# A change to a kernel

A Trainium2 kernel in raw Bass. Each change is traced through the code before it is run; then its result is given, and at the end why.

## The inputs

The reference program's inputs, by name, type and shape:

~~~text
x: float32 [8, 512, 256]
cond_1024: float32 [8, 256]
L0_cond_router_W: float32 [512, 8]
L0_cond_router_bias: float32 [8]
L0_cond_w1: float32 [256, 512]
L0_cond_w3: float32 [256, 512]
L0_cond_w2: float32 [512, 256]
L0_cond_W1e: float32 [8, 256, 256]
L0_cond_W2e: float32 [8, 256, 256]
L1_cond_Wxz: float32 [256, 256]
L1_cond_bxz: float32 [256]
L1_cond_Whz: float32 [256, 256]
L1_cond_bhz: float32 [256]
L1_cond_Wxr: float32 [256, 256]
L1_cond_bxr: float32 [256]
L1_cond_Whr: float32 [256, 256]
L1_cond_bhr: float32 [256]
L1_cond_Wxh: float32 [256, 256]
L1_cond_bxh: float32 [256]
L1_cond_Whh: float32 [256, 256]
L1_cond_bhh: float32 [256]
L1_cond_Whq: float32 [256, 256]
L1_cond_bhq: float32 [256]
~~~

## The kernel

This version passes the check below. Parts that the changes do not touch are left out, as marked.

~~~python
import concourse.bass as bass
from concourse import mybir
from contextlib import ExitStack
def moe_then_gru(nc, x, cond, router_w, router_b, w1, w3, w2, we1, we2,
                 wxz, bxz, whz, bhz, wxr, bxr, whr, bhr, wxh, bxh, whh, bhh, whq, bhq, out):
    F32 = mybir.dt.float32
    ALU = mybir.AluOpType
    ACT = mybir.ActivationFunctionType
    AX = mybir.AxisListType
    B, T, C = x.shape
    P = 128
    TS = P // B
    NT = T // TS
    KC = C // P
    HS = w1.shape[1]
    NE = we1.shape[0]
    HE = we1.shape[2]
    NSH = HS // P
    NUP = NSH + NE
    NDN = 1 + NE
    NG = 4
    GW = C // NG
    Q = 32
    NI = GW // Q
    GATES = 3
    RW = GATES * GW
    TOP_K = 2
    SHARE = 1.0 / (1 + TOP_K)
    HALF = TS // 2
    ctx = ExitStack()
    with ctx:
        def sb(name, shape):
            return ctx.enter_context(nc.sbuf_tensor(name, shape, F32))
        def sem(name):
            return ctx.enter_context(nc.semaphore(name))
        x_all = sb("x_all", [P, NT, C])
        xT_all = sb("xT_all", [P, NT, KC, P])
        cond_tok = sb("cond_tok", [P, C])
        condT = sb("condT", [P, KC, P])
        rw_sb = sb("rw_sb", [P, 2 * KC, NE])
        rbias = sb("rbias", [P, NE])
        w1_sb = sb("w1_sb", [P, KC, HS])
        w3_sb = sb("w3_sb", [P, KC, HS])
        w2_sb = sb("w2_sb", [P, NSH, C])
        we1_sb = sb("we1_sb", [P, NE, KC, HE])
        we2_sb = sb("we2_sb", [P, NE, HE // P, C])
        raw = [sb(f"raw{i}", [P, KC, C]) for i in range(7)]
        ordered = {r: sb(f"ordered{r}", [P, KC, C]) for r in (1, 3, 5, 6)}
# ... lines 49 to 51 left out
        bias_x = sb("bias_x", [P, NG, GATES, GW])
        bias_h = sb("bias_h", [P, NG, GATES, GW])
        bias_q = sb("bias_q", [P, C])
        ident = sb("ident", [P, P])
        zeros = sb("zeros", [P, P])
        rank = sb("rank", [P, NE])
        logits = sb("logits", [P, NT, NE])
        rbase = sb("rbase", [P, NE])
        score = sb("score", [P, NT, NE])
        sel = sb("sel", [P, NT, NE])
        hit = sb("hit", [P, NT, NE])
        first = sb("first", [P, NT, NE])
        mask = sb("mask", [P, NT, NE])
        gates_all = sb("gates_all", [P, NT, NE])
        best = sb("best", [P, NT])
        den = sb("den", [P, NT])
        rden = sb("rden", [P, NT])
        okay = sb("okay", [P, NT])
        xT_cur = sb("xT_cur", [P, KC, P])
        x_cur = sb("x_cur", [P, C])
        gates_cur = sb("gates_cur", [P, NE])
        sig = sb("sig", [P, NSH, P])
        hid = sb("hid", [P, NUP, 2 * P])
# ... lines 75 to 79 left out
        h0_rows = sb("h0_rows", [P, NI, Q])
# ... lines 81 to 89 left out
        h0T = sb("h0T", [P, NI, Q])
        hist = sb("hist", [P, TS, NI, B])
# ... lines 92 to 95 left out
        bank = [ctx.enter_context(nc.psum_tensor(f"bank{i}", [P, 512], F32)) for i in range(8)]
        r_ps, zc_ps = bank[0], bank[1]
        up_ps = bank[2:5]
        dn_ps = bank[5:7]
        misc = bank[7]
        tr_ps = bank[2:6]
        by_token = nc.dram_tensor("gate_inputs_by_token", [P, NG, RW], F32, kind="Internal").ap()
        ld_x = sem("ld_x")
        ld_router = sem("ld_router")
        ld_gru = sem("ld_gru")
        ld_bias = sem("ld_bias")
        ld_w13 = sem("ld_w13")
        ld_w2 = sem("ld_w2")
        ld_we1 = sem("ld_we1")
        ld_we2 = sem("ld_we2")
        ident0 = sem("ident0")
        ident_ready = sem("ident_ready")
        consts_ready = sem("consts_ready")
        ordered_done = sem("ordered_done")
        tr_done = sem("tr_done")
        tr_act = sem("tr_act")
        tr_dve = sem("tr_dve")
        logits_done = sem("logits_done")
        logits_ready = sem("logits_ready")
        score_ready = sem("score_ready")
        gates_ready = sem("gates_ready")
        dve_setup = sem("dve_setup")
        bias_ready = sem("bias_ready")
        xT_loaded = sem("xT_loaded")
        xg_loaded = sem("xg_loaded")
# ... lines 126 to 140 left out
        bits_set = sem("bits_set")
        seeded_r = sem("seeded_r")
        seeded_zc = sem("seeded_zc")
        hT_ready = sem("hT_ready")
# ... lines 145 to 154 left out
        cand_done = sem("cand_done")
        yst_ready = sem("yst_ready")
        y_done = sem("y_done")
        x_res_loaded = sem("x_res_loaded")
        y_bias_done = sem("y_bias_done")
        y_ready = sem("y_ready")
        out_stored = sem("out_stored")
        XG = NT * KC // 4
        WORDER = [(0, "x", 0), (2, "x", 1), (4, "x", 2), (1, "h", 0), (3, "h", 1), (5, "h", 2), (6, "q", 0)]
        WSCALE = {"x": [1.0, 1.0, 1.0], "h": [0.5, 0.5, 0.25], "q": [0.5]}
        WGROUPS = [(r, kind, gate, k) for r, kind, gate in WORDER for k in range(KC)]
        NTR = XG + 1 + len(WGROUPS)
        gru_w = [wxr, whr, wxz, whz, wxh, whh, whq]
        gate_bx = [bxr, bxz, bxh]
        gate_bh = [bhr, bhz, bhh]
        LDX, LDR, LDG = 16 * B, 16 * (2 + B), 16 * (7 + NG)
        LDB = 16 * (2 * GATES * 1 + 1)
        def evacuate(m):
            src = tr_ps[m % 4]
            if m < XG:
                n = 4 // KC
                return xT_all[:, m * n:(m + 1) * n, :, :].rearrange("p n k t -> p (n k t)"), src[:, 0:512], 1.0
            if m == XG:
                return condT[:, :, :].rearrange("p k t -> p (k t)"), src[:, 0:C], 1.0
            _, kind, gate, k = WGROUPS[m - XG - 1]
            s = WSCALE[kind][gate]
            if kind == "x":
                return wxT[:, k, :, gate, :], src[:, 0:C].rearrange("p (j n) -> p j n", j=NG), s
            if kind == "h":
                return whT[:, gate, k, :], src[:, 0:C], s
            return wqT[:, k, :], src[:, 0:C], s
        XP_STEP = 2
        Y_STEP = XP_STEP + KC * GATES
        UNITS = [~0, 0, ~1, 1, ~2, 2, ~3, 3] + list(range(NSH, NE))
        UP_MM = 2 * KC
# ... lines 190 to 207 left out
        def stages(n):
            return 0 <= n < NT, n + 2 < NT, 0 <= n + 1 < NT, 0 <= n - 1 < NT
        def iterations(eng, body):
            for n in (-2, -1, 0, 1):
                body(n, *stages(n), n + 3 < NT)
            with eng.Fori(2, NT - 3) as i:
                body(i, True, True, True, True, True)
            for n in range(NT - 3, NT + 1):
                body(n, *stages(n), n + 3 < NT)
        def above(n, least):
            return n >= least if isinstance(n, int) else True
        block = ctx.enter_context(nc.Block())
        @block.sync
        def _(sp):
            for b in range(B):
                sp.dma_start(x_all[b * TS:(b + 1) * TS, :, :],
                             x[b, :, :].rearrange("(n t) c -> t n c", t=TS)).then_inc(ld_x, 16)
            sp.dma_start(rw_sb[:, :, :], router_w.rearrange("(k p) e -> p k e", p=P)).then_inc(ld_router, 16)
            sp.dma_start(rbias[:, :], router_b.rearrange("(a e) -> a e", a=1).to_broadcast([P, NE])).then_inc(ld_router, 16)
            for b in range(B):
                sp.dma_start(cond_tok[b * TS:(b + 1) * TS, :],
                             cond[b:b + 1, :].to_broadcast([TS, C])).then_inc(ld_router, 16)
            for r in range(7):
                sp.dma_start(raw[r][:, :, :], gru_w[r].rearrange("(o p) c -> p o c", p=P)).then_inc(ld_gru, 16)
            sp.wait_ge(consts_ready, 1)
            for j in range(NG):
                sp.dma_start(h0_rows[Q * j:Q * j + B, :, :], cond[:, GW * j:GW * (j + 1)].rearrange("b (i q) -> b i q", i=NI)).then_inc(ld_gru, 16)
            sp.dma_start(w1_sb[:, :, :], w1.rearrange("(k p) h -> p k h", p=P)).then_inc(ld_w13, 16)
            sp.dma_start(w3_sb[:, :, :], w3.rearrange("(k p) h -> p k h", p=P)).then_inc(ld_w13, 16)
            sp.dma_start(we1_sb[:, :, :, :], we1.rearrange("e (k p) h -> p e k h", p=P)).then_inc(ld_we1, 16)
            sp.dma_start(w2_sb[:, :, :], w2.rearrange("(k p) c -> p k c", p=P)).then_inc(ld_w2, 16)
            sp.dma_start(we2_sb[:, :, :, :], we2.rearrange("e (k p) c -> p e k c", p=P)).then_inc(ld_we2, 16)
            for gate in range(GATES):
                for dst, src in ((bias_x, gate_bx[gate]), (bias_h, gate_bh[gate])):
                    sp.dma_start(dst[:, :, gate, :], src.rearrange("(a j n) -> a j n", a=1, j=NG)
                                 .to_broadcast([P, NG, GW])).then_inc(ld_bias, 16)
            sp.dma_start(bias_q[:, :], bhq.rearrange("(a c) -> a c", a=1).to_broadcast([P, C])).then_inc(ld_bias, 16)
            sp.wait_ge(tr_act, 1)
            sp.dma_start(xT_cur[:, :, :], xT_all[:, 0, :, :]).then_inc(xT_loaded, 16)
            def gate_rows(half, done):
                for j in range(NG):
                    src = by_token[:, j, :].rearrange("(b t) c -> b t c", b=B)[:, half * HALF:(half + 1) * HALF, :]
                    sp.dma_start(xs[Q * j:Q * j + B, half * HALF:(half + 1) * HALF, :], src).then_inc(done, 16)
            def body(n, scan, moe, proj, outs, more):
                if moe:
                    if above(n, -1):
                        sp.wait_ge(acc_done, NDN * (n + 2))
                    sp.wait_ge(gates_ready, 1)
                    sp.dma_start(x_cur[:, :], x_all[:, bass.ds(n + 2, 1), :].rearrange("p a c -> p (a c)")).then_inc(xg_loaded, 16)
                    sp.dma_start(gates_cur[:, :], gates_all[:, bass.ds(n + 2, 1), :].rearrange("p a c -> p (a c)")).then_inc(xg_loaded, 16)
                if proj:
                    sp.wait_ge(acc_done, NDN * (n + 2))
                    sp.dma_start(x_all[:, bass.ds(n + 1, 1), :].rearrange("p a c -> p (a c)"), x1_cur[:, :]).then_inc(x1_stored, 16)
                if outs:
                    if above(n, 2):
                        sp.wait_ge(y_ready, n - 1)
                    if not proj:
                        sp.wait_ge(x1_stored, 16 * n)
                    sp.dma_start(x_res[:, :], x_all[:, bass.ds(n - 1, 1), :].rearrange("p a c -> p (a c)")).then_inc(x_res_loaded, 16)
                if proj:
                    sp.wait_ge(xp_ready, GATES * (n + 2))
                    sp.dma_start(by_token, xproj[:, :, :]).then_inc(xp_stored, 16)
                    sp.wait_ge(xp_stored, 16 * (n + 2))
                    gate_rows(0, xs_first)
                if outs:
                    sp.wait_ge(y_ready, n)
                    sp.dma_start(out_tile(n - 1), y_out[:, :]).then_inc(out_stored, 16)
                if more:
                    sp.wait_ge(up_done, NUP * (n + 3))
                    sp.dma_start(xT_cur[:, :, :], xT_all[:, bass.ds(n + 3, 1), :, :].rearrange("p a k t -> p (a k) t")).then_inc(xT_loaded, 16)
                if proj:
                    if scan:
                        sp.wait_ge(seeded_zc, TS * (n + 1))
                    gate_rows(1, xs_second)
            def out_tile(n):
                return out[:, bass.ds(n * TS, TS), :]
# ... lines 284 to 286 left out
        def _(pool):
            pool.memset(h0_rows[:, :, :], 0.0).then_inc(ident0, 1)
            pool.memset(ident[:, :], 0.0).then_inc(ident0, 1)
            pool.wait_ge(ident0, 2)
            pool.affine_select(out=ident[:, :], in_=ident[:, :], compare_op=ALU.not_equal, fill=1.0, base=0,
                               pattern=[[-1, P]], channel_multiplier=1).then_inc(ident_ready, 1)
            for e in range(NE):
                pool.memset(rank[:, e:e + 1], float(NE - e)).then_inc(ident0, 1)
            pool.memset(zeros[:, :], 0.0).then_inc(ident0, 1)
            pool.memset(xs[:, :, :], 0.0).then_inc(ident0, 1)
            pool.wait_ge(ident0, 2 + NE + 2)
            pool.drain().then_inc(consts_ready, 1)
            pool.wait_ge(ld_gru, LDG)
            for r, w in ordered.items():
                for o in range(KC):
                    pool.tensor_copy(w[:, o, :].rearrange("p (i j c) -> p i j c", i=NI, j=NG),
                                     raw[r][:, o, :].rearrange("p (j i c) -> p i j c", j=NG, i=NI)).then_inc(ordered_done, 1)
        @block.scalar
        def _(act):
            for m in range(0, NTR, 2):
                act.wait_ge(tr_done, m + 1)
                dst, src, s = evacuate(m)
                act.activation(dst, src, ACT.Copy, scale=s).then_inc(tr_act, 1)
            act.wait_ge(logits_ready, 1)
            act.activation(score[:, :, :], logits[:, :, :], ACT.Sigmoid).then_inc(score_ready, 1)
            def consume_up(n, place):
                u, ps = UNITS[place], up_ps[place % len(up_ps)]
                act.wait_ge(up_done, NUP * (n + 2) + place + 1)
                if u < 0:
                    act.activation(sig[:, ~u, :], ps[:, 0:P], ACT.Tanh, scale=0.5).then_inc(sig_done, 1)
                else:
                    act.activation(hid[:, NSH + u, :], ps[:, 0:2 * P], ACT.Gelu).then_inc(gelu_ready, 1)
            def seed(n, s, ps, cols, used, done):
                if isinstance(n, int) and n == 0 and s == 0:
                    act.wait_ge(bits_set, 2)
                    act.wait_ge(consts_ready, 1)
                else:
                    act.wait_ge(used, TS * n + s)
                act.activation(ps[:, 0:cols.stop - cols.start], xs[:, s, cols], ACT.Copy).then_inc(done, 1)
            def seed_r(n, s):
                seed(n, s, r_ps, slice(0, GW), tr_ready, seeded_r)
            def seed_zc(n, s):
                seed(n, s, zc_ps, slice(GW, RW), th_ready, seeded_zc)
            def body(n, scan, moe, proj, outs, more):
                for s in range(TS):
                    after = (n, s + 1) if s + 1 < TS and scan else (n + 1, 0) if s + 1 == TS and proj else None
                    if scan:
                        act.wait_ge(r_done, TS * n + s + 1)
                        act.activation(t_r[:, :, :].rearrange("p i q -> p (i q)"), r_ps[:, 0:GW], ACT.Tanh, scale=0.5).then_inc(tr_ready, 1)
                    if after:
                        seed_r(*after)
                    if scan:
                        act.wait_ge(z_done, TS * n + s + 1)
                        act.activation(t_z[:, :, :].rearrange("p i q -> p (i q)"), zc_ps[:, 0:GW], ACT.Tanh, scale=0.5).then_inc(tz_ready, 1)
                    if outs and s == 0:
                        act.wait_ge(hT_ready, NI * (TS * n + 1))
                        if above(n, 2):
                            act.wait_ge(y_done, n - 1)
                        act.activation(yst[:, :, :].rearrange("p i (b t) -> p i b t", b=B),
                                       hist[:, :, :, :].rearrange("p t i b -> p i b t"), ACT.Copy).then_inc(yst_ready, 1)
                    if moe:
                        for u in ACT_GAP1.get(s, []):
                            consume_up(n, u)
                    if scan:
                        act.wait_ge(c_done, TS * n + s + 1)
                        act.activation(t_h[:, :, :].rearrange("p i q -> p (i q)"), zc_ps[:, GW:2 * GW], ACT.Tanh).then_inc(th_ready, 1)
                    if after:
                        seed_zc(*after)
                    if moe:
                        for u in ACT_GAP2.get(s, []):
                            consume_up(n, u)
                    if scan and s == HALF - 2:
                        act.wait_ge(xs_second, 16 * NG * (n + 1))
                    if proj and s == TS - 2:
                        act.wait_ge(xs_first, 16 * NG * (n + 2))
                    if proj and s == XP_STEP - 1:
                        act.wait_ge(x1T_done, n + 2)
                        act.activation(x1T[:, :, :].rearrange("p k t -> p (k t)"), misc[:, 0:C], ACT.Copy)\
                           .then_inc(x1T_ready, 1)
            iterations(act, body)
        @block.vector
        def _(dve):
            chain = [0]
            def link(ins):
                chain[0] += 1
                ins.then_inc(dve_setup, 1)
                dve.wait_ge(dve_setup, chain[0])
            for m in range(1, NTR, 2):
                dve.wait_ge(tr_done, m + 1)
                dst, src, s = evacuate(m)
                dve.tensor_scalar(dst, src, s, None, ALU.mult).then_inc(tr_dve, 1)
            dve.wait_ge(ld_router, LDR)
            dve.wait_ge(consts_ready, 1)
            dve.wait_ge(logits_done, 1)
            over_tiles = lambda a: a.rearrange("p (a e) -> p a e", a=1).to_broadcast([P, NT, NE])
            over_experts = lambda a: a.rearrange("p (n a) -> p n a", a=1).to_broadcast([P, NT, NE])
            link(dve.tensor_copy(rbase[:, :], misc[:, NT * NE:(NT + 1) * NE]))
            dve.tensor_tensor(logits[:, :, :], misc[:, 0:NT * NE].rearrange("p (n e) -> p n e", e=NE),
                              over_tiles(rbase[:, :]), ALU.add).then_inc(logits_ready, 1)
            dve.wait_ge(score_ready, 1)
            link(dve.tensor_tensor(sel[:, :, :], score[:, :, :], over_tiles(rbias[:, :]), ALU.add))
            for k in range(TOP_K):
                link(dve.tensor_reduce(best[:, :], sel[:, :, :], AX.X, ALU.max))
                link(dve.tensor_tensor(hit[:, :, :], sel[:, :, :], over_experts(best[:, :]), ALU.is_equal))
                link(dve.tensor_tensor(hit[:, :, :], hit[:, :, :], over_tiles(rank[:, :]), ALU.mult))
# ... lines 392 to 395 left out
                    link(dve.scalar_tensor_tensor(sel[:, :, :], first[:, :, :], -1e30, sel[:, :, :], ALU.mult, ALU.add))
                else:
                    link(dve.tensor_tensor(mask[:, :, :], mask[:, :, :], first[:, :, :], ALU.add))
            link(dve.tensor_tensor(score[:, :, :], score[:, :, :], mask[:, :, :], ALU.mult))
            link(dve.tensor_reduce(den[:, :], score[:, :, :], AX.X, ALU.add))
            link(dve.tensor_scalar(okay[:, :], den[:, :], 1e-9, None, ALU.is_gt))
            link(dve.tensor_scalar(rden[:, :], den[:, :], 1e-9, None, ALU.add))
            link(dve.reciprocal(rden[:, :], rden[:, :]))
            link(dve.scalar_tensor_tensor(rden[:, :], rden[:, :], SHARE, okay[:, :], ALU.mult, ALU.mult))
            link(dve.tensor_scalar(okay[:, :], okay[:, :], -SHARE / TOP_K, SHARE / TOP_K, ALU.mult, ALU.add))
            link(dve.tensor_tensor(score[:, :, :], score[:, :, :], over_experts(rden[:, :]), ALU.mult))
            link(dve.tensor_tensor(mask[:, :, :], mask[:, :, :], over_experts(okay[:, :]), ALU.mult))
            dve.tensor_tensor(gates_all[:, :, :], score[:, :, :], mask[:, :, :], ALU.add).then_inc(gates_ready, 1)
            dve.wait_ge(ld_bias, LDB)
            dve.tensor_tensor(bias_x[:, :, :, :], bias_x[:, :, :, :], bias_h[:, :, :, :], ALU.add).then_inc(bias_ready, 1)
            dve.wait_ge(ld_gru, LDG)
            link(dve.transpose(h0T[:, :, :].rearrange("p i q -> p (i q)"), h0_rows[:, :, :].rearrange("p i q -> p (i q)")))
            for i in range(NI):
                dve.tensor_scalar(hist[:, TS - 1, i, :], h0T[:, i, 0:B], 2.0, None, ALU.mult).then_inc(hT_ready, 1)
            def shared_hidden(n, u, second):
                ps = up_ps[UNITS.index(~u) % len(up_ps)]
                if not second:
                    dve.wait_ge(sig_done, NSH * (n + 2) + u + 1)
                    dve.scalar_tensor_tensor(hid[:, u, P:2 * P], sig[:, u, :], 1.0, ps[:, 0:P], ALU.add, ALU.mult)\
                       .then_inc(silu_done, 1)
                else:
                    dve.wait_ge(silu_done, NSH * (n + 2) + u + 1)
                    dve.tensor_tensor(hid[:, u, 0:P], hid[:, u, P:2 * P], ps[:, P:2 * P], ALU.mult).then_inc(shared_ready, 1)
            def accumulate(n, g):
                ps = dn_ps[g % 2]
                dve.wait_ge(dn_done, NDN * (n + 2) + g + 1)
                if g == 0:
                    dve.wait_ge(xg_loaded, 32 * (n + 3))
                    if above(n, -1):
                        dve.wait_ge(acc_done, NDN * (n + 2))
                    dve.scalar_tensor_tensor(acc[:, :], ps[:, 0:C], 0.5 * SHARE, x_cur[:, :], ALU.mult, ALU.add)\
                       .then_inc(acc_done, 1)
                    return
                dve.wait_ge(acc_done, NDN * (n + 2) + g)
                if g == NDN - 1 and above(n, -1):
                    dve.wait_ge(x1T_done, n + 2)
                    dve.wait_ge(x1_stored, 16 * (n + 2))
                dve.scalar_tensor_tensor((x1_cur if g == NDN - 1 else acc)[:, :], ps[:, 0:C], gates_cur[:, g - 1:g],
                                         acc[:, :], ALU.mult, ALU.add).then_inc(acc_done, 1)
# ... lines 440 to 453 left out
            def finish_out(n):
                dve.wait_ge(y_done, n)
                if above(n, 2):
                    dve.wait_ge(y_ready, n - 1)
                dve.tensor_tensor(y_bias[:, :], misc[:, 0:C], bias_q[:, :], ALU.add).then_inc(y_bias_done, 1)
            def add_x1(n):
                dve.wait_ge(y_bias_done, n)
                dve.wait_ge(x_res_loaded, 16 * n)
                if above(n, 2):
                    dve.wait_ge(out_stored, 16 * (n - 1))
                dve.tensor_tensor(y_out[:, :], y_bias[:, :], x_res[:, :], ALU.add).then_inc(y_ready, 1)
            def body(n, scan, moe, proj, outs, more):
                for s in range(TS):
                    old, new = hist[:, (s - 1) % TS, :, :], hist[:, s, :, :]
                    g = NI * (TS * n + s)
                    if scan:
                        dve.wait_ge(tr_ready, TS * n + s + 1)
                        for i in range(NI):
                            dve.transpose(t_rT[:, i, :], t_r[:, i, :]).then_inc(trT_done, 1)
                        for i in range(NI):
                            dve.wait_ge(trT_done, g + i + 1)
                            dve.scalar_tensor_tensor(rhT[:, i, :], t_rT[:, i, 0:B], 1.0, old[:, i, :], ALU.add, ALU.mult)\
                               .then_inc(rhT_ready, 1)
                        dve.wait_ge(tz_ready, TS * n + s + 1)
                        dve.transpose(t_zT[:, :, :].rearrange("p i q -> p (i q)"), t_z[:, :, :].rearrange("p i q -> p (i q)"))\
                           .then_inc(tzT_done, 1)
                        dve.wait_ge(tzT_done, TS * n + s + 1)
                        dve.scalar_tensor_tensor(zsT[:, :, :], t_zT[:, :, 0:B], 1.0, old, ALU.add, ALU.mult)
                    if outs and s == Y_STEP + NI:
                        add_x1(n)
                    if moe:
                        for u, second in SILU_GAP1.get(s, []):
                            shared_hidden(n, u, second)
                    if moe and s in ADD_GAP1:
                        accumulate(n, ADD_GAP1[s])
                    if scan:
                        dve.wait_ge(th_ready, TS * n + s + 1)
                        for i in range(NI):
                            dve.transpose(t_hT[:, i, :], t_h[:, i, :]).then_inc(thT_done, 1)
                        for i in range(NI):
                            dve.wait_ge(thT_done, g + i + 1)
                            dve.scalar_tensor_tensor(candT[:, i, :], t_zT[:, i, 0:B], -1.0, t_hT[:, i, 0:B], ALU.add, ALU.mult)\
                               .then_inc(cand_done, 1)
                        for i in range(NI):
                            dve.wait_ge(cand_done, g + i + 1)
                            dve.scalar_tensor_tensor(new[:, i, :], zsT[:, i, :], 0.5, candT[:, i, :], ALU.mult, ALU.subtract)\
                               .then_inc(hT_ready, 1)
                    if s == 0 and proj:
                        accumulate(n - 1, NDN - 1)
                    if proj and s >= XP_STEP and (s - XP_STEP) % 2 == 1 and s < Y_STEP:
                        add_bias(n, (s - XP_STEP) // 2)
                    if moe:
                        for u, second in SILU_GAP2.get(s, []):
                            shared_hidden(n, u, second)
                    if outs and s == Y_STEP + NI - 1:
                        finish_out(n)
                    if moe and s in ADD_GAP2:
                        accumulate(n, ADD_GAP2[s])
            iterations(dve, body)
        @block.tensor
        def _(pe):
            pe.wait_ge(ident_ready, 1)
            pe.wait_ge(consts_ready, 1)
            for p in (r_ps, zc_ps):
                pe.matmul(p[:, 0:2 * GW], zeros[:, :], zeros[:, 0:2 * GW], start=True, stop=True).then_inc(bits_set, 1)
            def transposes(m):
                if m >= 4:
                    pe.wait_ge(tr_act if m % 2 == 0 else tr_dve, (m - 4) // 2 + 1)
                dst = tr_ps[m % 4]
                if m < XG:
                    blocks = [x_all[:, (4 * m + i) // KC, ((4 * m + i) % KC) * P:((4 * m + i) % KC + 1) * P] for i in range(4)]
                elif m == XG:
                    blocks = [cond_tok[:, k * P:(k + 1) * P] for k in range(KC)]
                else:
                    r, kind, gate, k = WGROUPS[m - XG - 1]
                    blocks = [(raw[r] if kind == "x" else ordered[r])[:, o, k * P:(k + 1) * P] for o in range(KC)]
                for i, blk in enumerate(blocks):
                    last = pe.transpose(dst[:, i * P:(i + 1) * P], blk, ident[:, :])
                last.then_inc(tr_done, 1)
            pe.wait_ge(ld_x, LDX)
            for m in range(XG):
                transposes(m)
            pe.wait_ge(ld_router, LDR)
            transposes(XG)
            pe.wait_ge(ld_gru, LDG)
            pe.wait_ge(ordered_done, len(ordered) * KC)
            for m in range(XG + 1, NTR):
                transposes(m)
            pe.wait_ge(tr_act, XG // 2 + 1)
            pe.wait_ge(tr_dve, XG // 2)
            for k in range(KC):
                pe.matmul(misc[:, NT * NE:(NT + 1) * NE], condT[:, k, :], rw_sb[:, KC + k, :], start=(k == 0), stop=(k == KC - 1))
            for n in range(NT):
                for k in range(KC):
                    last = pe.matmul(misc[:, n * NE:(n + 1) * NE], xT_all[:, n, k, :], rw_sb[:, k, :],
                                     start=(k == 0), stop=(k == KC - 1))
            last.then_inc(logits_done, 1)
            pe.wait_ge(tr_act, (NTR + 1) // 2)
            pe.wait_ge(tr_dve, NTR // 2)
            def up(n, m):
                place, half, k = m // UP_MM, m % UP_MM // KC, m % KC
                u, ring = UNITS[place], len(up_ps)
                if m % UP_MM == 0:
                    if place == 0:
                        pe.wait_ge(xT_loaded, 16 * (n + 3))
                    if place >= ring:
                        before = UNITS[place - ring]
                        if before < 0:
                            pe.wait_ge(shared_ready, NSH * (n + 2) + ~before + 1)
                        else:
                            pe.wait_ge(gelu_ready, NE * (n + 2) + before + 1)
                    elif above(n, -1):
                        pe.wait_ge(gelu_ready, NE * (n + 1) + UNITS[place - ring] + 1)
                if u < 0:
                    w = (w1_sb, w3_sb)[half][:, k, ~u * P:(~u + 1) * P]
                else:
                    w = we1_sb[:, u, k, half * P:(half + 1) * P]
                last = pe.matmul(up_ps[place % ring][:, half * P:(half + 1) * P], w, xT_cur[:, k, :],
                                 start=(k == 0), stop=(k == KC - 1))
                if m % UP_MM == UP_MM - 1:
                    last.then_inc(up_done, 1)
            def down_shared(n, u):
                if u == 0:
                    if above(n, -1):
                        pe.wait_ge(acc_done, NDN * (n + 2))
                pe.wait_ge(shared_ready, NSH * (n + 2) + u + 1)
                last = pe.matmul(dn_ps[0][:, 0:C], hid[:, u, 0:P], w2_sb[:, u, :], start=(u == 0), stop=(u == NSH - 1))
                if u == NSH - 1:
                    last.then_inc(dn_done, 1)
            def down(n, e, k):
                if k == 0:
                    pe.wait_ge(gelu_ready, NE * (n + 2) + e + 1)
                    if e > 0:
                        pe.wait_ge(acc_done, NDN * (n + 2) + e)
                last = pe.matmul(dn_ps[(1 + e) % 2][:, 0:C], hid[:, NSH + e, k * P:(k + 1) * P], we2_sb[:, e, k, :],
                                 start=(k == 0), stop=(k == HE // P - 1))
                if k == HE // P - 1:
                    last.then_inc(dn_done, 1)
            def transpose_x1(n):
                pe.wait_ge(acc_done, NDN * (n + 2))
                if above(n, 2):
                    pe.wait_ge(y_bias_done, n - 1)
                elif above(n, 0):
                    pe.wait_ge(xp_ready, GATES * (n + 1))
                else:
                    pe.wait_ge(logits_ready, 1)
                for k in range(KC):
                    last = pe.transpose(misc[:, k * P:(k + 1) * P], x1_cur[:, k * P:(k + 1) * P], ident[:, :])
                last.then_inc(x1T_done, 1)
            def project(n, q, k):
                if k == 0:
                    if q == 0:
                        pe.wait_ge(x1T_ready, n + 2)
                    if q > 0 or above(n, 0):
                        pe.wait_ge(xp_ready, GATES * (n + 1) + q)
                last = pe.matmul(misc[:, 0:C], x1T[:, k, :],
                                 wxT[:, k, :, :, :].rearrange("p j g c -> p (j g c)")[:, q * C:(q + 1) * C],
                                 start=(k == 0), stop=(k == KC - 1))
                if k == KC - 1:
                    last.then_inc(xp_done, 1)
            def output(n, i, proj):
                if i == 0:
                    pe.wait_ge(yst_ready, n)
                    if proj:
                        pe.wait_ge(xp_ready, GATES * (n + 2))
                    else:
                        pe.wait_ge(y_bias_done, n - 1)
                last = pe.matmul(misc[:, 0:C], yst[:, i, :], wqT[:, i, :], start=(i == 0), stop=(i == NI - 1))
                if i == NI - 1:
                    last.then_inc(y_done, 1)
            def gate_product(ps, col, gate, lhsT, i):
                for j in range(NG):
                    last = pe.matmul(ps[Q * j:Q * j + B, col:col + GW], lhsT[:, i, :],
                                     whT[:, gate, i, j * GW:(j + 1) * GW], start=False, stop=(i == NI - 1),
                                     tile_position=(0, Q * j), skip_group_check=True)
                return last
            def body(n, scan, moe, proj, outs, more):
                for s in range(TS):
                    hT = hist[:, (s - 1) % TS, :, :]
                    g = NI * (TS * n + s)
                    if scan:
                        for i in range(NI):
                            pe.wait_ge(hT_ready, g + i + 1)
                            if i == 0:
                                pe.wait_ge(seeded_r, TS * n + s + 1)
                            last = gate_product(r_ps, 0, 0, hT, i)
                        last.then_inc(r_done, 1)
                        pe.wait_ge(seeded_zc, TS * n + s + 1)
                        for i in range(NI):
                            last = gate_product(zc_ps, 0, 1, hT, i)
                        last.then_inc(z_done, 1)
                    if proj and s == XP_STEP - 1:
                        transpose_x1(n)
                    if proj and XP_STEP <= s < Y_STEP:
                        project(n, (s - XP_STEP) // 2, (s - XP_STEP) % 2)
                    if outs and Y_STEP <= s < Y_STEP + NI:
                        output(n, s - Y_STEP, proj)
                    if moe:
                        for m in UP_GAP1.get(s, []):
                            up(n, m)
                        for e, k in DN_GAP1.get(s, []):
                            down_shared(n, k) if e == "shared" else down(n, e, k)
                    if scan:
                        for i in range(NI):
                            pe.wait_ge(rhT_ready, g + i + 1)
                            if i == 0:
                                pe.wait_ge(tz_ready, TS * n + s + 1)
                            last = gate_product(zc_ps, GW, 2, rhT, i)
                        last.then_inc(c_done, 1)
                    if moe:
                        for m in UP_GAP2.get(s, []):
                            up(n, m)
                        for e, k in DN_GAP2.get(s, []):
                            down_shared(n, k) if e == "shared" else down(n, e, k)
            pe.wait_ge(ld_w13, 32)
            pe.wait_ge(ld_we1, 16)
            pe.wait_ge(ld_w2, 16)
            pe.wait_ge(ld_we2, 16)
            iterations(pe, body)
_INS = ['x', 'cond_1024', 'L0_cond_router_W', 'L0_cond_router_bias', 'L0_cond_w1', 'L0_cond_w3', 'L0_cond_w2',
        'L0_cond_W1e', 'L0_cond_W2e', 'L1_cond_Wxz', 'L1_cond_bxz', 'L1_cond_Whz', 'L1_cond_bhz', 'L1_cond_Wxr',
        'L1_cond_bxr', 'L1_cond_Whr', 'L1_cond_bhr', 'L1_cond_Wxh', 'L1_cond_bxh', 'L1_cond_Whh', 'L1_cond_bhh',
        'L1_cond_Whq', 'L1_cond_bhq']
def kernel(**inputs):
# ... lines 678 to 682 left out
    for name in _INS:
        a = np.ascontiguousarray(inputs[name])
        arrays[f"in_{name}"] = a
        args.append(nc.dram_tensor(f"in_{name}", a.shape, mybir.dt.from_np(a.dtype), kind="ExternalInput").ap())
    args.append(nc.dram_tensor("out_0", arrays["in_x"].shape, mybir.dt.float32, kind="ExternalOutput").ap())
# ... lines 688 to 691 left out
~~~

## The check

Each version is built for the chip and then run in the instruction-level simulator with its race detector on. The run must end, and the outputs must be finite and agree with the reference within bounds. A version can fail by a data race, a semaphore race, a deadlock, NaN or inf, wrong values, a read of memory that it has not written, or a refusal by the build. The simulator fills memory that was never written with NaN and refuses most reads of bytes that still belong to an earlier tile. The race detector takes semaphore waits and drains, with what follows from them, as order. Queue order serves between TensorE's matmuls and transposes, except in the row-tile case below; on another engine it does not order a compute instruction's write after an earlier compute instruction's read, whatever the distance. It also counts as data races, when nothing orders them, two engines on one PSUM bank and 32-partition quadrant, reads included; two matmuls from different row tiles of one tiling mode into one bank and quadrant; and two Pool instructions in which different Q7 cores both read or both write the same 16 partitions, the cores being counted from each operand's start partition. A wait on an engine's compute instruction covers its earlier compute instructions. Most reads of SBUF or PSUM bytes last written under another tensor's name are refused, padding included.

## Change 1, to the kernel above

~~~diff
--- before.py
+++ after.py
@@ -38,6 +38,7 @@
         cond_tok = sb("cond_tok", [P, C])
         condT = sb("condT", [P, KC, P])
         rw_sb = sb("rw_sb", [P, 2 * KC, NE])
+        rw_wide = sb("rw_wide", [P, KC, Q])
         rbias = sb("rbias", [P, NE])
         w1_sb = sb("w1_sb", [P, KC, HS])
         w3_sb = sb("w3_sb", [P, KC, HS])
@@ -98,9 +99,10 @@
         up_ps = bank[2:5]
         dn_ps = bank[5:7]
         misc = bank[7]
-        tr_ps = bank[2:6]
+        tr_ps = bank[0:4]
+        lg_ps = bank[4:6]
         by_token = nc.dram_tensor("gate_inputs_by_token", [P, NG, RW], F32, kind="Internal").ap()
-        ld_x = sem("ld_x")
+        ld_x = [sem(f"ld_x{h}") for h in range(2)]
         ld_router = sem("ld_router")
         ld_gru = sem("ld_gru")
         ld_bias = sem("ld_bias")
@@ -115,6 +117,10 @@
         tr_done = sem("tr_done")
         tr_act = sem("tr_act")
         tr_dve = sem("tr_dve")
+        rw_zeroed = sem("rw_zeroed")
+        rw_ready = sem("rw_ready")
+        lg_done = sem("lg_done")
+        lgT_ready = sem("lgT_ready")
         logits_done = sem("logits_done")
         logits_ready = sem("logits_ready")
         score_ready = sem("score_ready")
@@ -155,15 +161,18 @@
         cand_done = sem("cand_done")
         yst_ready = sem("yst_ready")
         y_done = sem("y_done")
+        kept_busy = sem("kept_busy")
         x_res_loaded = sem("x_res_loaded")
         y_bias_done = sem("y_bias_done")
         y_ready = sem("y_ready")
         out_stored = sem("out_stored")
         XG = NT * KC // 4
+        TG = NT // (2 * NG)
         WORDER = [(0, "x", 0), (2, "x", 1), (4, "x", 2), (1, "h", 0), (3, "h", 1), (5, "h", 2), (6, "q", 0)]
         WSCALE = {"x": [1.0, 1.0, 1.0], "h": [0.5, 0.5, 0.25], "q": [0.5]}
         WGROUPS = [(r, kind, gate, k) for r, kind, gate in WORDER for k in range(KC)]
         NTR = XG + 1 + len(WGROUPS)
+        LG_AFTER = XG + GATES * KC
         gru_w = [wxr, whr, wxz, whz, wxh, whh, whq]
         gate_bx = [bxr, bxz, bxh]
         gate_bh = [bhr, bhz, bhh]
@@ -219,9 +228,10 @@
         block = ctx.enter_context(nc.Block())
         @block.sync
         def _(sp):
-            for b in range(B):
-                sp.dma_start(x_all[b * TS:(b + 1) * TS, :, :],
-                             x[b, :, :].rearrange("(n t) c -> t n c", t=TS)).then_inc(ld_x, 16)
+            for h in range(2):
+                for b in range(B):
+                    sp.dma_start(x_all[b * TS:(b + 1) * TS, h * NT // 2:(h + 1) * NT // 2, :],
+                                 x[b, h * T // 2:(h + 1) * T // 2, :].rearrange("(n t) c -> t n c", t=TS)).then_inc(ld_x[h], 16)
             sp.dma_start(rw_sb[:, :, :], router_w.rearrange("(k p) e -> p k e", p=P)).then_inc(ld_router, 16)
             sp.dma_start(rbias[:, :], router_b.rearrange("(a e) -> a e", a=1).to_broadcast([P, NE])).then_inc(ld_router, 16)
             for b in range(B):
@@ -235,13 +245,13 @@
             sp.dma_start(w1_sb[:, :, :], w1.rearrange("(k p) h -> p k h", p=P)).then_inc(ld_w13, 16)
             sp.dma_start(w3_sb[:, :, :], w3.rearrange("(k p) h -> p k h", p=P)).then_inc(ld_w13, 16)
             sp.dma_start(we1_sb[:, :, :, :], we1.rearrange("e (k p) h -> p e k h", p=P)).then_inc(ld_we1, 16)
-            sp.dma_start(w2_sb[:, :, :], w2.rearrange("(k p) c -> p k c", p=P)).then_inc(ld_w2, 16)
-            sp.dma_start(we2_sb[:, :, :, :], we2.rearrange("e (k p) c -> p e k c", p=P)).then_inc(ld_we2, 16)
             for gate in range(GATES):
                 for dst, src in ((bias_x, gate_bx[gate]), (bias_h, gate_bh[gate])):
                     sp.dma_start(dst[:, :, gate, :], src.rearrange("(a j n) -> a j n", a=1, j=NG)
                                  .to_broadcast([P, NG, GW])).then_inc(ld_bias, 16)
             sp.dma_start(bias_q[:, :], bhq.rearrange("(a c) -> a c", a=1).to_broadcast([P, C])).then_inc(ld_bias, 16)
+            sp.dma_start(w2_sb[:, :, :], w2.rearrange("(k p) c -> p k c", p=P)).then_inc(ld_w2, 16)
+            sp.dma_start(we2_sb[:, :, :, :], we2.rearrange("e (k p) c -> p e k c", p=P)).then_inc(ld_we2, 16)
             sp.wait_ge(tr_act, 1)
             sp.dma_start(xT_cur[:, :, :], xT_all[:, 0, :, :]).then_inc(xT_loaded, 16)
             def gate_rows(half, done):
@@ -252,8 +262,8 @@
                 if moe:
                     if above(n, -1):
                         sp.wait_ge(acc_done, NDN * (n + 2))
+                    sp.dma_start(x_cur[:, :], x_all[:, bass.ds(n + 2, 1), :].rearrange("p a c -> p (a c)")).then_inc(xg_loaded, 16)
                     sp.wait_ge(gates_ready, 1)
-                    sp.dma_start(x_cur[:, :], x_all[:, bass.ds(n + 2, 1), :].rearrange("p a c -> p (a c)")).then_inc(xg_loaded, 16)
                     sp.dma_start(gates_cur[:, :], gates_all[:, bass.ds(n + 2, 1), :].rearrange("p a c -> p (a c)")).then_inc(xg_loaded, 16)
                 if proj:
                     sp.wait_ge(acc_done, NDN * (n + 2))
@@ -303,10 +313,15 @@
                                      raw[r][:, o, :].rearrange("p (j i c) -> p i j c", j=NG, i=NI)).then_inc(ordered_done, 1)
         @block.scalar
         def _(act):
+            def copy_logits(eng, h):
+                eng.wait_ge(lg_done, h + 1)
+                eng.activation(hid[:, 2 * h:2 * h + 2, :].rearrange("p u t -> p (u t)"), lg_ps[h][:, :], ACT.Copy).then_inc(lgT_ready, 1)
             for m in range(0, NTR, 2):
                 act.wait_ge(tr_done, m + 1)
                 dst, src, s = evacuate(m)
                 act.activation(dst, src, ACT.Copy, scale=s).then_inc(tr_act, 1)
+                if m == XG:
+                    copy_logits(act, 0)
             act.wait_ge(logits_ready, 1)
             act.activation(score[:, :, :], logits[:, :, :], ACT.Sigmoid).then_inc(score_ready, 1)
             def consume_up(n, place):
@@ -371,21 +386,34 @@
                 chain[0] += 1
                 ins.then_inc(dve_setup, 1)
                 dve.wait_ge(dve_setup, chain[0])
+            dve.memset(rw_wide[:, :, :], 0.0).then_inc(rw_zeroed, 1)
+            over_tiles = lambda a: a.rearrange("p (a e) -> p a e", a=1).to_broadcast([P, NT, NE])
+            over_experts = lambda a: a.rearrange("p (n a) -> p n a", a=1).to_broadcast([P, NT, NE])
             for m in range(1, NTR, 2):
                 dve.wait_ge(tr_done, m + 1)
                 dst, src, s = evacuate(m)
                 dve.tensor_scalar(dst, src, s, None, ALU.mult).then_inc(tr_dve, 1)
-            dve.wait_ge(ld_router, LDR)
-            dve.wait_ge(consts_ready, 1)
-            dve.wait_ge(logits_done, 1)
-            over_tiles = lambda a: a.rearrange("p (a e) -> p a e", a=1).to_broadcast([P, NT, NE])
-            over_experts = lambda a: a.rearrange("p (n a) -> p n a", a=1).to_broadcast([P, NT, NE])
-            link(dve.tensor_copy(rbase[:, :], misc[:, NT * NE:(NT + 1) * NE]))
-            dve.tensor_tensor(logits[:, :, :], misc[:, 0:NT * NE].rearrange("p (n e) -> p n e", e=NE),
-                              over_tiles(rbase[:, :]), ALU.add).then_inc(logits_ready, 1)
-            dve.wait_ge(score_ready, 1)
-            link(dve.tensor_tensor(sel[:, :, :], score[:, :, :], over_tiles(rbias[:, :]), ALU.add))
-            for k in range(TOP_K):
+                if m == XG - 1:
+                    dve.wait_ge(ld_router, LDR)
+                    dve.wait_ge(rw_zeroed, 1)
+                    for k in range(KC):
+                        dve.tensor_copy(rw_wide[:, k, 0:NE], rw_sb[:, k, :]).then_inc(rw_ready, 1)
+                    dve.wait_ge(lg_done, 2)
+                    dve.tensor_copy(hid[:, 2:4, :].rearrange("p u t -> p (u t)"), lg_ps[1][:, :]).then_inc(lgT_ready, 1)
+                if m == LG_AFTER - 1:
+                    dve.wait_ge(logits_done, 1)
+                    link(dve.tensor_copy(rbase[:, :], misc[:, NT * NE:(NT + 1) * NE]))
+                    dve.tensor_tensor(logits[:, :, :], misc[:, 0:NT * NE].rearrange("p (n e) -> p n e", e=NE),
+                                      over_tiles(rbase[:, :]), ALU.add).then_inc(logits_ready, 1)
+            dve.wait_ge(ld_gru, LDG)
+            link(dve.transpose(h0T[:, :, :].rearrange("p i q -> p (i q)"), h0_rows[:, :, :].rearrange("p i q -> p (i q)")))
+            for i in range(NI):
+                dve.tensor_scalar(hist[:, TS - 1, i, :], h0T[:, i, 0:B], 2.0, None, ALU.mult).then_inc(hT_ready, 1)
+            def choose(k):
+                if k == 0:
+                    dve.wait_ge(consts_ready, 1)
+                    dve.wait_ge(score_ready, 1)
+                    link(dve.tensor_tensor(sel[:, :, :], score[:, :, :], over_tiles(rbias[:, :]), ALU.add))
                 link(dve.tensor_reduce(best[:, :], sel[:, :, :], AX.X, ALU.max))
                 link(dve.tensor_tensor(hit[:, :, :], sel[:, :, :], over_experts(best[:, :]), ALU.is_equal))
                 link(dve.tensor_tensor(hit[:, :, :], hit[:, :, :], over_tiles(rank[:, :]), ALU.mult))
@@ -396,22 +424,21 @@
                     link(dve.scalar_tensor_tensor(sel[:, :, :], first[:, :, :], -1e30, sel[:, :, :], ALU.mult, ALU.add))
                 else:
                     link(dve.tensor_tensor(mask[:, :, :], mask[:, :, :], first[:, :, :], ALU.add))
-            link(dve.tensor_tensor(score[:, :, :], score[:, :, :], mask[:, :, :], ALU.mult))
-            link(dve.tensor_reduce(den[:, :], score[:, :, :], AX.X, ALU.add))
-            link(dve.tensor_scalar(okay[:, :], den[:, :], 1e-9, None, ALU.is_gt))
-            link(dve.tensor_scalar(rden[:, :], den[:, :], 1e-9, None, ALU.add))
-            link(dve.reciprocal(rden[:, :], rden[:, :]))
-            link(dve.scalar_tensor_tensor(rden[:, :], rden[:, :], SHARE, okay[:, :], ALU.mult, ALU.mult))
-            link(dve.tensor_scalar(okay[:, :], okay[:, :], -SHARE / TOP_K, SHARE / TOP_K, ALU.mult, ALU.add))
-            link(dve.tensor_tensor(score[:, :, :], score[:, :, :], over_experts(rden[:, :]), ALU.mult))
-            link(dve.tensor_tensor(mask[:, :, :], mask[:, :, :], over_experts(okay[:, :]), ALU.mult))
-            dve.tensor_tensor(gates_all[:, :, :], score[:, :, :], mask[:, :, :], ALU.add).then_inc(gates_ready, 1)
-            dve.wait_ge(ld_bias, LDB)
-            dve.tensor_tensor(bias_x[:, :, :, :], bias_x[:, :, :, :], bias_h[:, :, :, :], ALU.add).then_inc(bias_ready, 1)
-            dve.wait_ge(ld_gru, LDG)
-            link(dve.transpose(h0T[:, :, :].rearrange("p i q -> p (i q)"), h0_rows[:, :, :].rearrange("p i q -> p (i q)")))
-            for i in range(NI):
-                dve.tensor_scalar(hist[:, TS - 1, i, :], h0T[:, i, 0:B], 2.0, None, ALU.mult).then_inc(hT_ready, 1)
+            def make_gates():
+                link(dve.tensor_tensor(score[:, :, :], score[:, :, :], mask[:, :, :], ALU.mult))
+                link(dve.tensor_reduce(den[:, :], score[:, :, :], AX.X, ALU.add))
+                link(dve.tensor_scalar(okay[:, :], den[:, :], 1e-9, None, ALU.is_gt))
+                link(dve.tensor_scalar(rden[:, :], den[:, :], 1e-9, None, ALU.add))
+                link(dve.reciprocal(rden[:, :], rden[:, :]))
+                link(dve.scalar_tensor_tensor(rden[:, :], rden[:, :], SHARE, okay[:, :], ALU.mult, ALU.mult))
+                link(dve.tensor_scalar(okay[:, :], okay[:, :], -SHARE / TOP_K, SHARE / TOP_K, ALU.mult, ALU.add))
+                link(dve.tensor_tensor(score[:, :, :], score[:, :, :], over_experts(rden[:, :]), ALU.mult))
+                link(dve.tensor_tensor(mask[:, :, :], mask[:, :, :], over_experts(okay[:, :]), ALU.mult))
+                dve.tensor_tensor(gates_all[:, :, :], score[:, :, :], mask[:, :, :], ALU.add).then_inc(gates_ready, 1)
+            def gate_biases():
+                dve.wait_ge(ld_bias, LDB)
+                dve.tensor_tensor(bias_x[:, :, :, :], bias_x[:, :, :, :], bias_h[:, :, :, :], ALU.add).then_inc(bias_ready, 1)
+            SETUP = {1: lambda: choose(0), 3: lambda: choose(1), 6: make_gates, 15: gate_biases}
             def shared_hidden(n, u, second):
                 ps = up_ps[UNITS.index(~u) % len(up_ps)]
                 if not second:
@@ -509,13 +536,13 @@
                         finish_out(n)
                     if moe and s in ADD_GAP2:
                         accumulate(n, ADD_GAP2[s])
+                    if isinstance(n, int) and n == -2 and s in SETUP:
+                        SETUP[s]()
             iterations(dve, body)
         @block.tensor
         def _(pe):
             pe.wait_ge(ident_ready, 1)
             pe.wait_ge(consts_ready, 1)
-            for p in (r_ps, zc_ps):
-                pe.matmul(p[:, 0:2 * GW], zeros[:, :], zeros[:, 0:2 * GW], start=True, stop=True).then_inc(bits_set, 1)
             def transposes(m):
                 if m >= 4:
                     pe.wait_ge(tr_act if m % 2 == 0 else tr_dve, (m - 4) // 2 + 1)
@@ -530,32 +557,51 @@
                 for i, blk in enumerate(blocks):
                     last = pe.transpose(dst[:, i * P:(i + 1) * P], blk, ident[:, :])
                 last.then_inc(tr_done, 1)
-            pe.wait_ge(ld_x, LDX)
-            for m in range(XG):
-                transposes(m)
+            for h in range(2):
+                pe.wait_ge(ld_x[h], LDX)
+                for m in range(h * XG // 2, (h + 1) * XG // 2):
+                    transposes(m)
             pe.wait_ge(ld_router, LDR)
             transposes(XG)
-            pe.wait_ge(ld_gru, LDG)
-            pe.wait_ge(ordered_done, len(ordered) * KC)
-            for m in range(XG + 1, NTR):
-                transposes(m)
+            pe.wait_ge(rw_ready, KC)
             pe.wait_ge(tr_act, XG // 2 + 1)
             pe.wait_ge(tr_dve, XG // 2)
+            for h in range(2):
+                for k in range(KC):
+                    for j in range(NG):
+                        first_tile = (h * NG + j) * TG
+                        last = pe.matmul(lg_ps[h][Q * j:Q * (j + 1), :], rw_wide[:, k, :],
+                                         xT_all[:, first_tile:first_tile + TG, k, :],
+                                         start=(k == 0), stop=(k == KC - 1), tile_position=(0, Q * j), skip_group_check=True)
+                last.then_inc(lg_done, 1)
+            pe.wait_ge(ld_gru, LDG)
+            for m in range(XG + 1, LG_AFTER + 1):
+                transposes(m)
             for k in range(KC):
                 pe.matmul(misc[:, NT * NE:(NT + 1) * NE], condT[:, k, :], rw_sb[:, KC + k, :], start=(k == 0), stop=(k == KC - 1))
-            for n in range(NT):
-                for k in range(KC):
-                    last = pe.matmul(misc[:, n * NE:(n + 1) * NE], xT_all[:, n, k, :], rw_sb[:, k, :],
-                                     start=(k == 0), stop=(k == KC - 1))
+            for h in range(2):
+                pe.wait_ge(lgT_ready, h + 1)
+                for i in range(TG):
+                    last = pe.matmul(misc[:, 0:NT * NE].rearrange("p (h j i e) -> p h i j e", h=2, j=NG, i=TG)[:, h, i, :, :],
+                                     hid[:, 2 * h:2 * h + 2, :].rearrange("p u t -> p (u t)")[:, i * P:(i + 1) * P],
+                                     ident[:, :].rearrange("p (j q) -> p j q", j=NG)[:, :, 0:NE], start=True, stop=True)
             last.then_inc(logits_done, 1)
+            pe.wait_ge(ordered_done, len(ordered) * KC)
+            for m in range(LG_AFTER + 1, NTR):
+                transposes(m)
             pe.wait_ge(tr_act, (NTR + 1) // 2)
             pe.wait_ge(tr_dve, NTR // 2)
+            for p in (r_ps, zc_ps):
+                pe.matmul(p[:, 0:2 * GW], zeros[:, :], zeros[:, 0:2 * GW], start=True, stop=True).then_inc(bits_set, 1)
             def up(n, m):
                 place, half, k = m // UP_MM, m % UP_MM // KC, m % KC
                 u, ring = UNITS[place], len(up_ps)
                 if m % UP_MM == 0:
                     if place == 0:
                         pe.wait_ge(xT_loaded, 16 * (n + 3))
+                        if isinstance(n, int) and n == -2:
+                            pe.wait_ge(ld_w13, 32)
+                            pe.wait_ge(ld_we1, 16)
                     if place >= ring:
                         before = UNITS[place - ring]
                         if before < 0:
@@ -576,6 +622,9 @@
                 if u == 0:
                     if above(n, -1):
                         pe.wait_ge(acc_done, NDN * (n + 2))
+                    else:
+                        pe.wait_ge(ld_w2, 16)
+                        pe.wait_ge(ld_we2, 16)
                 pe.wait_ge(shared_ready, NSH * (n + 2) + u + 1)
                 last = pe.matmul(dn_ps[0][:, 0:C], hid[:, u, 0:P], w2_sb[:, u, :], start=(u == 0), stop=(u == NSH - 1))
                 if u == NSH - 1:
@@ -627,6 +676,9 @@
                                      whT[:, gate, i, j * GW:(j + 1) * GW], start=False, stop=(i == NI - 1),
                                      tile_position=(0, Q * j), skip_group_check=True)
                 return last
+            def keep_busy(count):
+                for _ in range(count):
+                    pe.matmul(up_ps[0][:, 0:2 * P], zeros[:, :], w1_sb[:, 0, 0:2 * P], start=True, stop=True).then_inc(kept_busy, 1)
             def body(n, scan, moe, proj, outs, more):
                 for s in range(TS):
                     hT = hist[:, (s - 1) % TS, :, :]
@@ -653,6 +705,8 @@
                             up(n, m)
                         for e, k in DN_GAP1.get(s, []):
                             down_shared(n, k) if e == "shared" else down(n, e, k)
+                    elif scan:
+                        keep_busy(1)
                     if scan:
                         for i in range(NI):
                             pe.wait_ge(rhT_ready, g + i + 1)
@@ -665,10 +719,8 @@
                             up(n, m)
                         for e, k in DN_GAP2.get(s, []):
                             down_shared(n, k) if e == "shared" else down(n, e, k)
-            pe.wait_ge(ld_w13, 32)
-            pe.wait_ge(ld_we1, 16)
-            pe.wait_ge(ld_w2, 16)
-            pe.wait_ge(ld_we2, 16)
+                    elif scan:
+                        keep_busy(2)
             iterations(pe, body)
 _INS = ['x', 'cond_1024', 'L0_cond_router_W', 'L0_cond_router_bias', 'L0_cond_w1', 'L0_cond_w3', 'L0_cond_w2',
         'L0_cond_W1e', 'L0_cond_W2e', 'L1_cond_Wxz', 'L1_cond_bxz', 'L1_cond_Whz', 'L1_cond_bhz', 'L1_cond_Wxr',
~~~

### Trace

1. Hunks in order.
 - SBUF `rw_wide` [P, KC, Q] is added.
 - `tr_ps` moves to banks 0-3, and `lg_ps` takes banks 4-5.
 - `ld_x` becomes two semaphores. New are `rw_zeroed`, `rw_ready`, `lg_done`, `lgT_ready`, `kept_busy`, `TG` and `LG_AFTER`.
 - Sync: x loads in halves, w2/we2 go after the biases, and the `x_cur` load goes before the `gates_ready` wait.
 - Scalar: `copy_logits` after m == XG.
 - Vector: memset and copies of `rw_wide`, a copy into `hid[:, 2:4]`, logits read at m == LG_AFTER-1, h0 earlier, top-k, gates and biases moved into body n=-2.
 - Tensor: split x wait, wide logits, transposed selection into `misc`, later `bits_set`, weight waits moved, `keep_busy`.

2. Sizes. `4 // KC`, `(s - XP_STEP) // 2` and the four-block transposes fit KC=2, so C=256, GW=64, NI=2. A full 512-column `lg_ps` row needs TG=4, so NT=32. `UNITS` gives NSH=4. `UP_MM = 2*KC` with `half*P` gives HE=256. Then XG=16, NTR=31, LG_AFTER=22. `SETUP` key 15 needs TS at least 16. `rw_wide` costs 256 bytes per partition.

3. Does each half of x land before use? Half h writes `x_all[..., h*16:(h+1)*16, :]` with B DMAs on its own semaphore, and LDX=16*B is the full total for each. PE reads tiles 0-15 for m=0..7 after `ld_x[0]`, and tiles 16-31 for m=8..15 after `ld_x[1]`. That matches.

4. The moved `x_cur` load at n=-2 reads tile 0. Sync has passed `sp.wait_ge(tr_act, 1)`, which follows transpose 0, which follows `ld_x[0]`. At n=-1 tile 1 is covered likewise. Later tiles follow `acc_done`, behind PE's second x wait. Overwriting `x_cur` still waits for `acc_done` NDN*(n+2).

5. Transpose ring. m=4 waits `tr_act` 1 for bank 0, m=5 waits `tr_dve` 1 for bank 1, and m=16 waits `tr_act` 7 (m=12). Nothing else uses banks 0-3 until `tr_act` 16 and `tr_dve` 15, the complete counts for 31 groups. Only then come the two zero matmuls into banks 0 and 1. They set the bits over columns 0:128, and ACT's first seed waits `bits_set` 2. The bits are not disturbed afterwards.

6. `rw_wide`: memset, `rw_zeroed` wait, then two copies of columns 0:NE after `ld_router`. PE waits `rw_ready` 2, which covers the memset as an earlier DVE instruction. Columns NE..31 are zeros, not NaN.

7. Cycle around the logits? DVE after m=15 gives `rw_ready` 2, then waits `lg_done` 2. PE needs `tr_act` 9 (m=0..16 even, before `copy_logits`) and `tr_dve` 8 (m=1..15 odd, already given). ACT then waits `lg_done` 1. Each is supplied without needing the waiter.

8. Wide matmuls: `lg_ps[h][32j:32j+32, :]`, K=128, moving `xT_all[:, 4 tiles, k, :]`, 512 columns, one bank. `start=True` on k=0 for quadrant j clears only that quadrant, as the Trainium skill's PSUM page states, so interleaving j inside k loses no partial sum. All tiles span the full rows and differ in column, so there is no row-tile conflict. The output pattern is 2-D against a 3-D moving one with equal counts, 512; the Trainium skill does not say that ranks must match.

9. Selection: hid partition 32j+e, column i*128+t holds the logit of tile (4h+j)*4+i. The stationary slice is [128,128]; the moving identity `[:, j, 0:NE]` picks 32j+e. The output view `(h j i e)` at h,i addresses tile h*16+j*4+i. First: h=0,i=0,j=0 gives tile 0. Middle: h=0,i=2,j=3 gives tile 14. Last: h=1,i=3,j=3 gives tile 31. These agree with `first_tile`. Repeated `start=True` in `misc` clears bits, not data, and no later matmul accumulates there before its own start. The cond columns are complete before.

10. Can `lgT_ready >= 1` be met by the wrong increment? ACT increments for h=0 and DVE for h=1, which looks like a semaphore race. Before that wait, PE ran `transposes(22)`, waiting `tr_act` (22-4)//2+1 = 10, which is evacuation m=18; ACT issues it after `copy_logits` at m=16. `transposes(21)` waited `tr_dve` 17//2+1 = 9, evacuation m=17, after DVE's copy at m=15. A wait on a compute instruction covers earlier compute instructions of that engine, so both copies and increments precede the `lgT_ready` waits. The value is already 2. The data are safe; only a detector that compares increments alone would object.

11. `hid` reuse: slots 0-3 are next written by `shared_hidden`, behind `sig_done`, ACT, `up_done` and PE's earlier logits matmuls. Gelu writes slots 4 upward. Bank 4 (up) and bank 5 (down) were read by the two copies, both ordered before PE's reuse by step 10.

12. `misc`: DVE reads after `logits_done`; PE's next write there is `transpose_x1(-1)`, behind `logits_ready` 1. DVE waits `logits_done` after evacuating m=21. PE needs up to transpose 22 only, so nothing circles. m=17..22 use `raw`; `ordered` begins at 23, after its wait.

13. Removed DVE waits. `rbias` is covered by `ld_router` at m=15, and `rank` by `consts_ready` in `choose(0)`. `score` is covered by `score_ready`, and ACT issues the sigmoid before its body. The h0 transpose waits LDG, whose h0 DMAs follow `consts_ready`, hence the memset. `link` still serialises the chain across s=1,3,6. Part of `choose` is left out; its shared body is unchanged.

14. Deadlock through the gates? Sync at n=-2 holds at `gates_ready` until DVE s=6. Accumulation g=0 waits `xg_loaded` 32, so it must fall after s=6. The gap tables are left out. Shared work occupies the first eight places, 32 of the 48 up matmuls, which suggests a later step; the printed lines cannot settle it. Tile 0's `xT_cur` and the weights were issued before the hold.

15. Bias: `gate_biases` runs at s=15 of n=-2, before any projection add at n=-1; `add_bias` is left out. The w2/we2 waits sit at u==0 of n=-2, the w1/w3/we1 waits at place 0. Down work for expert 0 ahead of shared u==0 would escape them, but its order is in the left-out tables.

16. `keep_busy` runs at n=NT-2 and NT-1, writing bank 2 columns 0:256. Its last reader is place 9, unit 5, a Gelu; `down(NT-3, 5, 0)` waited `gelu_ready` for it. Earlier DVE readers were covered by `shared_ready`. PE has waited for `w1_sb`, and `zeros` by `consts_ready`. No up matmul follows, the row tile is full, and nobody waits on `kept_busy`, which ends at 3*TS*2.

17. Weighing. No certain fault appears. The riskiest access is PE's read of `hid` behind the two-engine `lgT_ready`, closed by `tr_act` 10 and `tr_dve` 9 inside `transposes(22)` and `transposes(21)`. The residual risks are a semaphore report there and the unseen schedule of accumulation 0. A pass is forecast.

Verdict before the run: it passes the check (chance of passing: 77 in 100).

### Result

The version passed the check.

## Why change 1 passed

A near version failed with a semaphore race:

~~~text
SemaphoreRace: PE (I-4400) waits for semaphore $100 ld_x >= 128, which can be met by SP (I-52) (incremented it to 16), SP (I-53) (incremented it to 32), SP (I-54) (incremented it to 48), SP (I-55) (incremented it to 64), SP (I-56) (incremented it to 80), SP (I-57) (incremented it to 96), SP (I-58) (incremented it to 112), SP (I-59) (incremented it to 128) and also by SP (I-60) (incremented it to 144), SP (I-61) (incremented it to 160), SP (I-62) (incremented it to 176), SP (I-63) (incremented it to 192), SP (I-64) (incremented it to 208), SP (I-65) (incremented it to 224), SP (I-66) (incremented it to 240), SP (I-67) (incremented it to 256): on hardware the wait may pass after either.
~~~

From that version to this one:

~~~diff
--- before.py
+++ after.py
@@ -103,5 +103,5 @@
         lg_ps = bank[4:6]
         by_token = nc.dram_tensor("gate_inputs_by_token", [P, NG, RW], F32, kind="Internal").ap()
-        ld_x = sem("ld_x")
+        ld_x = [sem(f"ld_x{h}") for h in range(2)]
         ld_router = sem("ld_router")
         ld_gru = sem("ld_gru")
@@ -232,5 +232,5 @@
                 for b in range(B):
                     sp.dma_start(x_all[b * TS:(b + 1) * TS, h * NT // 2:(h + 1) * NT // 2, :],
-                                 x[b, h * T // 2:(h + 1) * T // 2, :].rearrange("(n t) c -> t n c", t=TS)).then_inc(ld_x, 16)
+                                 x[b, h * T // 2:(h + 1) * T // 2, :].rearrange("(n t) c -> t n c", t=TS)).then_inc(ld_x[h], 16)
             sp.dma_start(rw_sb[:, :, :], router_w.rearrange("(k p) e -> p k e", p=P)).then_inc(ld_router, 16)
             sp.dma_start(rbias[:, :], router_b.rearrange("(a e) -> a e", a=1).to_broadcast([P, NE])).then_inc(ld_router, 16)
@@ -559,5 +559,5 @@
                 last.then_inc(tr_done, 1)
             for h in range(2):
-                pe.wait_ge(ld_x, LDX * (h + 1))
+                pe.wait_ge(ld_x[h], LDX)
                 for m in range(h * XG // 2, (h + 1) * XG // 2):
                     transposes(m)
~~~

The split x load is where this change could most easily have broken. PE transposes tiles 0-15 while the eight DMAs of the second half may still be in flight. In the near version all sixteen DMAs ended in `.then_inc(ld_x, 16)`, and PE waited `pe.wait_ge(ld_x, LDX * (h + 1))`. With B = 8 the first wait is for 128. The message says that SP (I-52) to (I-59) can meet it, and so can (I-60) to (I-67), which belong to the second half.

The rule comes from the message. The Trainium skill's DMA page gives the hardware reason: engines finish independently, so when DMAs in flight share a semaphore, a later DMA's early completions can fill the count before an earlier one has landed. Nothing on SP separates the two halves.

Here `ld_x = [sem(f"ld_x{h}") for h in range(2)]`, `.then_inc(ld_x[h], 16)` and `pe.wait_ge(ld_x[h], LDX)` give each half its own semaphore. Its only increments add up to 8 × 16 = 128, so the wait passes only when all eight DMAs of that half have completed. The second half is waited for in full before m = 8. The simulator run passed; the chip was not run.

The trace in hindsight. Step 3 decided the near fault: LDX is the full total of each `ld_x[h]`. It did not spell out the shared-semaphore hazard. A sentence of step 14 is false: it says that shared work occupies the first eight places, but `UNITS` begins `[~0, 0, ~1, 1, ~2, 2, ~3, 3]`, so shared units hold places 0, 2, 4 and 6 and experts 0 to 3 hold the places between; the verdict did not turn on it. Recounted: `transposes(22)` waits `tr_act` 10, evacuation 18, and `transposes(21)` waits `tr_dve` 9, evacuation 17; both follow the logits copies, so step 10 holds.

Step 14's "32 of the 48 up matmuls" needs NE = 8, which `we1.shape[0]` and the list of inputs give; step 16's last reader at "place 9, unit 5" rests on the same value. Steps 14 and 15 also rest on left-out gap tables and on the left-out `add_bias`. The pass settles, for the simulator, the doubts about a `lgT_ready` report, the output's rank, accumulation 0 against `gates_ready`, and the order of down work against the weight waits.

To carry over. When one DMA load is split so that work can start on its first part, check that a wait for that part uses a semaphore which the later part's DMAs either do not increment or increment only in an order after that wait or after the increments it counts, and that its value counts all of that part's increments.
